# A change to a kernel

A Trainium2 kernel in Tile for eight cores. Each change is traced through the code before it is run; then its result is given, and at the end why.

## The inputs

From the reference program:

~~~python
kernel_name = 'mk_xattn_ffn_d1_seqx_r8_41d876'
~~~

The reference program's inputs, by name, type and shape, before any split over the cores:

~~~text
x: bfloat16 [4, 256, 256]
ctx_1024: bfloat16 [4, 256, 128]
L0_xattn_in_proj_w: bfloat16 [256, 128]
L0_xattn_conv_w: bfloat16 [256, 4]
L0_xattn_conv_b: bfloat16 [256]
L0_xattn_x_proj_w: bfloat16 [40, 256]
L0_xattn_dt_proj_w: bfloat16 [256, 8]
L0_xattn_dt_proj_b: bfloat16 [256]
L0_xattn_A_log: bfloat16 [256, 16]
L0_xattn_D: bfloat16 [256]
L0_ffn_wg: bfloat16 [8, 256]
L0_ffn_gate_w: bfloat16 [8, 256, 512]
L0_ffn_up_w: bfloat16 [8, 256, 512]
L0_ffn_down_w: bfloat16 [8, 512, 256]
L0_ffn_shared_gate_w: bfloat16 [256, 512]
L0_ffn_shared_up_w: bfloat16 [256, 512]
L0_ffn_shared_down_w: bfloat16 [512, 256]
~~~

## The kernel

This version passes the check below.

~~~python
import numpy as np
import ml_dtypes
import concourse.bass as bass
import concourse.tile as tile
from concourse import mybir
BF = mybir.dt.bfloat16
F32 = mybir.dt.float32
AF = mybir.ActivationFunctionType
ALU = mybir.AluOpType
GROUPS = [list(range(8))]
def input_shard_spec():
    return {
        "ctx_1024": (("core_b", "hbm"), None, None),
        "L0_xattn_dt_proj_w": ("core_a", None),
        "L0_xattn_dt_proj_b": ("core_a",),
        "L0_xattn_A_log": ("core_a", None),
        "L0_xattn_D": ("core_a",),
    }
def _consts():
    p = np.arange(128)
    m = np.arange(128)
    sel = (p[:, None, None] % 32 == 8 * np.arange(4)[None, :, None] + m[None, None, :] // 16)
    win = np.arange(248)[None, :] == 120 + m[:, None] // 16
    parts = [sel.reshape(128, 512), win]
    return np.concatenate([a.astype(np.float32) for a in parts], axis=1).astype(ml_dtypes.bfloat16)
def kernel(tc, ins, outs):
    nc = tc.nc
    x, ctx = ins["x"], ins["ctx_1024"]
    out = outs[0]
    c_sel = nc.inline_tensor(_consts(), name="kconst_b")
    with tc.sbuf_pool(name="c", bufs=1) as cp, tc.sbuf_pool(name="w", bufs=1) as wp, tc.sbuf_pool(
        name="s", bufs=1
    ) as sp, tc.psum_pool(name="pa", bufs=3) as pa, tc.psum_pool(name="pb", bufs=2) as pb, tc.psum_pool(
        name="pm", bufs=1
    ) as pm, tc.manual_schedule():
        body(tc, nc, ins, x, ctx, out, c_sel, cp, wp, sp, pa, pb, pm)
def body(tc, nc, ins, x, ctx, out, c_sel, cp, wp, sp, pa, pb, pm):
    V, S, G, T, Q = nc.vector, nc.scalar, nc.gpsimd, nc.tensor, nc.sync
    NU = 4
    cw = sp.tile([128, 2, 4], BF, name="cw")
    ipw = sp.tile([128, 2, 128], BF, name="ipw")
    ctxn = sp.tile([128, 2, 128], BF, name="ctxn")
    cvb = sp.tile([128, 2], BF, name="cvb")
    zr = sp.tile([128, 256], BF, name="zr")
    xk = [sp.tile([64, 256], BF, name=f"xk{c}") for c in range(2)]
    dtl = sp.tile([8, 256], BF, name="dtl")
    xbc = sp.tile([128, 2, 256], BF, name="xbc")
    dtw = sp.tile([128, 8], BF, name="dtw")
    alog = sp.tile([128, 16], BF, name="alog")
    dtb = sp.tile([128, 1], BF, name="dtb")
    dD = sp.tile([128, 1], BF, name="dD")
    wgn = sp.tile([8, 256], BF, name="wgn")
    csel = cp.tile([128, 760], BF, name="csel")
    ident = cp.tile([128, 128], BF, name="ident")
    id32 = cp.tile([128, 128], F32, name="id32")
    xpw = ins["L0_xattn_x_proj_w"]
    warm = cp.tile([128, 256], BF, name="warm")
    V.memset(warm[:], 0.0)
    S.preload_act_table_set("silu_and_others")
    Q.dma_start(out=cw[:], in_=ins["L0_xattn_conv_w"].rearrange("(k p) d -> p k d", p=128))
    Q.dma_start(out=ipw[:], in_=ins["L0_xattn_in_proj_w"].rearrange("(k p) d -> p k d", p=128))
    Q.dma_start(out=ctxn[:], in_=ctx[0].rearrange("(k p) d -> p k d", p=128))
    Q.dma_start(out=dtl[:], in_=xpw[0:8, :])
    for i in range(2):
        Q.dma_start(
            out=xbc[:, i, :], in_=xpw[8 + 16 * i : 24 + 16 * i, :].unsqueeze(0).to_broadcast([8, 16, 256])
        )
    Q.dma_start(out=csel[:], in_=c_sel[:, :])
    G.memset(ident[:], 0.0)
    G.affine_select(
        out=ident[:], in_=ident[:], compare_op=ALU.not_equal, fill=1.0, base=0, pattern=[[-1, 128]],
        channel_multiplier=1,
    )
    G.dma_start(out=cvb[:], in_=ins["L0_xattn_conv_b"].rearrange("(k p) -> p k", p=128))
    G.dma_start(out=dtw[:], in_=ins["L0_xattn_dt_proj_w"][:, :])
    G.dma_start(out=dtb[:], in_=ins["L0_xattn_dt_proj_b"][:].unsqueeze(1))
    G.dma_start(out=alog[:], in_=ins["L0_xattn_A_log"][:, :])
    G.dma_start(out=dD[:], in_=ins["L0_xattn_D"][:].unsqueeze(1))
    sel = csel[:, 0:512]
    win = csel[:, 512:760]
    gw = wp.tile([128, 9, 2, 512], BF, name="gw")
    uw = wp.tile([128, 9, 2, 512], BF, name="uw")
    dw = wp.tile([128, 9, 4, 256], BF, name="dw")
    def load(t, n, pat, e0, e1):
        if e0 == 8:
            Q.dma_start(out=t[:, 8], in_=ins[f"L0_ffn_shared_{n}_w"].rearrange(pat[2:], p=128))
        else:
            Q.dma_start(out=t[:, e0:e1], in_=ins[f"L0_ffn_{n}_w"][e0:e1].rearrange(pat, p=128))
    GP, DP = "e (k p) i -> p e k i", "e (k p) i -> p e k i"
    GP1, DP1 = "  (k p) i -> p k i", "  (k p) i -> p k i"
    load(gw, "gate", GP1, 8, 9)
    load(uw, "up", GP1, 8, 9)
    Q.dma_start(out=wgn[:], in_=ins["L0_ffn_wg"][:, :])
    pid = Q.partition_id()
    Q.dma_start(out=zr[:], in_=x.rearrange("b l c -> (b l) c")[bass.ds((pid % 4) * 256 + (pid // 4) * 128, 128), :])
    for c in range(2):
        Q.dma_start(out=xk[c][:], in_=x[:, bass.ds(pid * 16 + 128 * c, 16), :])
    for t, n in ((gw, "gate"), (uw, "up")):
        for e in range(0, 8 if n == "gate" else 6, 2):
            load(t, n, GP, e, e + 2)
    pwm = pm.tile([128, 256], F32, name="pwm", tag="po")
    def keep_warm(n):
        for _ in range(n):
            T.matmul(pwm[:], lhsT=warm[:, 0:128], rhs=warm[:], start=True, stop=True)
    keep_warm(10)
    ctxT = sp.tile([128, 259], BF, name="ctxT")
    V.memset(ctxT[:, 0:3], 0.0)
    eps = cp.tile([128, 1], F32, name="eps")
    nhalf = cp.tile([128, 1], F32, name="nhalf")
    V.memset(eps[:], 1e-5)
    V.memset(nhalf[:], -0.5)
    dA = [[sp.tile([128, 4, 130], F32, name=f"dA{c}{q}") for q in range(NU)] for c in range(2)]
    dBu = [[sp.tile([128, 4, 130], BF, name=f"dBu{c}{q}") for q in range(NU)] for c in range(2)]
    hs = [[sp.tile([128, 4, 130], F32, name=f"hs{c}{q}") for q in range(NU)] for c in range(2)]
    hc = [[sp.tile([128, 4, 128], BF, name=f"hc{c}{q}") for q in range(NU)] for c in range(2)]
    dub = [[sp.tile([128, 4, 128], BF, name=f"dub{c}{q}") for q in range(NU)] for c in range(2)]
    for c in range(2):
        for q in range(NU):
            V.memset(dA[c][q][:, :, 0:2], 0.0)
            V.memset(dBu[c][q][:, :, 0:2], 0.0)
    cw32 = sp.tile([128, 4], F32, name="cw32")
    diag = sp.tile([128, 2, 4, 128], BF, name="diag")
    wk = sp.tile([128, 2, 4, 128], BF, name="wk")
    V.tensor_copy(cw32[:], cw[:, 1, :])
    for i, k in ((0, 0), (0, 1), (0, 2), (0, 3), (1, 0)):
        V.tensor_scalar(
            out=diag[:, i, k, :], in0=ident[:], scalar1=cw[:, i, k : k + 1], scalar2=None, op0=ALU.mult
        )
    for k in range(1, 4):
        S.activation(diag[:, 1, k, :], ident[:], AF.Copy, scale=cw32[:, k : k + 1])
    vpid = V.partition_id()
    h = vpid // 4
    pw = [pa.tile([128, 512], F32, name="pw", tag="a") for _ in range(2)]
    pt = pb.tile([128, 2, 128], BF, name="pt", tag="b")
    wkf = wk[:].rearrange("p a k e -> p a (k e)")
    for k in range(4):
        T.matmul(pw[0][:, 128 * k : 128 * k + 128], lhsT=ipw[:, 0, :], rhs=diag[:, 0, k], start=True, stop=True)
    for i in range(2):
        T.transpose(pt[:, i, :], ctxn[:, i, :], ident[:])
    for k in range(4):
        T.matmul(pw[1][:, 128 * k : 128 * k + 128], lhsT=ipw[:, 1, :], rhs=diag[:, 1, k], start=True, stop=True)
    V.tensor_copy(wkf[:, 0, 0:256], pw[0][:, 0:256])
    S.copy(wkf[:, 0, 256:512], pw[0][:, 256:512])
    V.tensor_copy(ctxT[:, 3:259], pt[:].rearrange("p k d -> p (k d)"))
    S.copy(wkf[:, 1, 0:256], pw[1][:, 0:256])
    V.tensor_copy(wkf[:, 1, 256:512], pw[1][:, 256:512])
    pu = pa.tile([128, 2, 256], F32, name="pu", tag="a")
    ptd = pb.tile([8, 128], BF, name="ptd", tag="b")
    dtwT = sp.tile([8, 128], BF, name="dtwT")
    ptb = pm.tile([128, 4, 128], BF, name="ptb", tag="py")
    pwd = pm.tile([128, 2, 128], F32, name="pwd", tag="misc")
    wdt = sp.tile([128, 2, 128], BF, name="wdt")
    wbc = sp.tile([128, 2, 2, 128], BF, name="wbc")
    def conv(i):
        for k in range(4):
            T.matmul(pu[:, i, :], lhsT=wk[:, i, k, :], rhs=ctxT[:, k : k + 256], start=(k == 0), stop=(k == 3))
    T.transpose(ptd[:], dtw[:], ident[:])
    V.tensor_copy(dtwT[:], ptd[:])
    conv(0)
    conv(1)
    for k in range(2):
        T.matmul(pwd[:, k, :], lhsT=dtl[:, k * 128 : (k + 1) * 128], rhs=dtwT[:], start=True, stop=True)
    V.tensor_copy(wdt[:], pwd[:])
    for i in range(2):
        for k in range(2):
            T.transpose(ptb[:, 2 * i + k, :], xbc[:, i, k * 128 : (k + 1) * 128], ident[:])
    V.tensor_copy(wbc[:].rearrange("p a b c -> p (a b c)"), ptb[:].rearrange("p a b -> p (a b)"))
    u = sp.tile([128, 2, 256], BF, name="u")
    for i in range(2):
        S.activation(u[:, i, :], pu[:, i, :], AF.Silu, bias=cvb[:, i : i + 1])
    S.preload_act_table_set("natural_log_exp_and_others")
    A = sp.tile([128, 16], F32, name="A")
    S.activation(A[:], alog[:], AF.Exp)
    selA = sp.tile([128, 32, 16], BF, name="selA")
    um = sp.tile([128, 256], BF, name="um")
    pd = pb.tile([128, 256], F32, name="pd", tag="b")
    for k in range(2):
        T.matmul(pd[:], lhsT=wdt[:, k, :], rhs=u[:, k, :], start=(k == 0), stop=(k == 1))
    pbc = pa.tile([128, 2, 256], F32, name="pbc", tag="a")
    for i in range(2):
        for k in range(2):
            T.matmul(pbc[:, i, :], lhsT=wbc[:, i, k, :], rhs=u[:, k, :], start=(k == 0), stop=(k == 1))
    dm = sp.tile([128, 256], F32, name="dm")
    de = sp.tile([128, 256], F32, name="de")
    dl = sp.tile([128, 256], F32, name="dl")
    bc = sp.tile([128, 2, 256], BF, name="bc")
    delta = sp.tile([128, 256], BF, name="delta")
    du = sp.tile([128, 256], BF, name="du")
    CS = [slice(0, 128), slice(128, 256)]
    V.tensor_scalar(out=dm[:, CS[0]], in0=pd[:, CS[0]], scalar1=dtb[:], scalar2=40.0, op0=ALU.add, op1=ALU.min)
    V.tensor_copy(um[:], u[:].rearrange("p k l -> p (k l)")[:, bass.ds(h * 256, 256)])
    V.tensor_scalar(out=dm[:, CS[1]], in0=pd[:, CS[1]], scalar1=dtb[:], scalar2=40.0, op0=ALU.add, op1=ALU.min)
    S.activation(de[:, CS[0]], dm[:, CS[0]], AF.Exp)
    S.activation(dl[:, CS[0]], de[:, CS[0]], AF.Ln, bias=1.0)
    S.copy(bc[:, 0, :], pbc[:, 0, :])
    S.activation(de[:, CS[1]], dm[:, CS[1]], AF.Exp)
    S.activation(dl[:, CS[1]], de[:, CS[1]], AF.Ln, bias=1.0)
    V.tensor_tensor(
        selA[:], sel.rearrange("p (r n) -> p r n", n=16), A[:].unsqueeze(1).to_broadcast([128, 32, 16]), op=ALU.mult
    )
    S.copy(bc[:, 1, :], pbc[:, 1, :])
    for c in range(2):
        V.scalar_tensor_tensor(delta[:, CS[c]], pd[:, CS[c]], dtb[:], dl[:, CS[c]], op0=ALU.add, op1=ALU.max)
        V.tensor_tensor(du[:, CS[c]], delta[:, CS[c]], um[:, CS[c]], op=ALU.mult)
        if c == 0:
            zst = sp.tile([128, 6], F32, name="zst")
            zmv = sp.tile([128, 2], F32, name="zmv")
            zrs = sp.tile([128, 1], F32, name="zrs")
            V.bn_stats(zst[:], zr[:])
            V.bn_aggr(zmv[:], zst[:])
            G.tensor_tensor(zrs[:], zmv[:, 1:2], eps[:], op=ALU.add)
            G.tensor_tensor(zrs[:], zrs[:], nhalf[:], op=ALU.pow)
    units = [(c, q) for c in range(2) for q in range(NU)]
    def feed(c, q):
        cs = CS[c]
        qs = slice(32 * q, 32 * q + 32)
        pA = pa.tile([128, 4, 128], F32, name="pA", tag="a")
        pB = pb.tile([128, 4, 128], F32, name="pB", tag="b")
        for r in range(4):
            T.matmul(
                pA[:, r, :], lhsT=selA[qs, 8 * r : 8 * r + 8, :].rearrange("p a n -> p (a n)"), rhs=delta[qs, cs],
                start=True, stop=True,
            )
        for r in range(4):
            T.matmul(pB[:, r, :], lhsT=sel[qs, 128 * r : 128 * r + 128], rhs=du[qs, cs], start=True, stop=True)
        S.activation(dA[c][q][:, :, 2:130], pA[:], AF.Exp, scale=-1.0)
        if (c, q) == (0, 0):
            dub[0][0] = pB
        else:
            S.copy(dub[c][q][:], pB[:])
    def drive(c, q):
        V.tensor_tensor(
            dBu[c][q][:, :, 2:130], dub[c][q][:],
            bc[:, 0, CS[c]].unsqueeze(1).to_broadcast([128, 4, 128]), op=ALU.mult,
        )
    def scan(c, q, r0=0, r1=4):
        V.tensor_tensor_scan(
            hs[c][q][:, r0:r1].rearrange("p a l -> p (a l)"), dA[c][q][:, r0:r1].rearrange("p a l -> p (a l)"),
            dBu[c][q][:, r0:r1].rearrange("p a l -> p (a l)"), 0.0, op0=ALU.mult, op1=ALU.add,
        )
    def read(eng, c, q, r0, r1):
        eng.tensor_tensor(
            hc[c][q][:, r0:r1], hs[c][q][:, r0:r1, 2:130],
            bc[:, 1, CS[c]].unsqueeze(1).to_broadcast([128, r1 - r0, 128]), op=ALU.mult,
        )
    def readout(c, q, nv=0):
        if nv:
            read(V, c, q, 4 - nv, 4)
        read(G, c, q, 0, 4 - nv)
        if c == 0:
            S.copy(dBu[1][q][:, :, 1:2], hs[0][q][:, :, 129:130])
    pys = {}
    def fold(c, q):
        if q == 0:
            pys[c] = pm.tile([128, 128], F32, name="py", tag="py")
            T.matmul(pys[c][:], lhsT=diagD[:], rhs=um[:, CS[c]], start=True, stop=False)
        for r in range(4):
            g = 4 * q + r
            T.matmul(
                pys[c][:], lhsT=win[:, 120 - 8 * g : 248 - 8 * g], rhs=hc[c][q][:, r, :], start=False, stop=(g == 15)
            )
    X = [sp.tile([128, 8, 16], F32, name=f"X{c}") for c in range(2)]
    F = [sp.tile([128, 4, 256], BF, name=f"F{c}") for c in range(2)]
    sz = sp.tile([128, 256], F32, name="sz")
    diagD = sp.tile([128, 128], BF, name="diagD")
    yg = [sp.tile([128, 128], F32, name=f"yg{c}") for c in range(2)]
    def gate(c):
        V.tensor_tensor(yg[c][:], pys[c][:], sz[:, CS[c]], op=ALU.mult)
    open_cc = {}
    def ready(key, dst):
        cm = tc.collective(replica_groups=GROUPS, shared_outs=[dst], sems=1)
        open_cc[key] = (cm, cm.__enter__(), dst)
    def send(key, *parts, **pattern):
        cm, cc, dst = open_cc.pop(key)
        (rs,) = cc.sems
        n = 0
        for o, i in parts:
            n += cc.remote_dma_broadcast_einops(o, i, remote_sem=rs, **pattern)
        cc.wait_inc(rs, n, acquire=[dst])
        cm.__exit__(None, None, None)
    def exchange(c):
        send(("x", c), (X[c][:], yg[c][:]), rearrange="R p (S a) -> S p R a")
    feed(0, 0)
    drive(0, 0)
    feed(0, 1)
    scan(0, 0)
    zn = sp.tile([128, 256], F32, name="zn")
    ze = sp.tile([128, 256], F32, name="ze")
    zl = sp.tile([128, 256], F32, name="zl")
    zs = sp.tile([128, 256], F32, name="zs")
    G.tensor_scalar(out=zn[:], in0=zr[:], scalar1=zmv[:, 0:1], scalar2=zrs[:], op0=ALU.subtract, op1=ALU.mult)
    G.tensor_scalar(out=diagD[:], in0=ident[:], scalar1=dD[:], scalar2=None, op0=ALU.mult)
    readout(0, 0)
    feed(0, 2)
    drive(0, 1)
    drive(0, 2)
    scan(0, 1)
    feed(0, 3)
    readout(0, 1)
    drive(0, 3)
    scan(0, 2)
    S.activation(ze[:], zn[:], AF.Exp, scale=-1.0)
    S.activation(zl[:], ze[:], AF.Ln, bias=1.0)
    S.activation(zs[:], zl[:], AF.Exp, scale=-1.0)
    ready(("x", 0), X[0][:])
    G.tensor_tensor(sz[:, 0:128], zn[:, 0:128], zs[:, 0:128], op=ALU.mult)
    readout(0, 2)
    fold(0, 0)
    feed(1, 0)
    scan(0, 3)
    readout(0, 3, 2)
    fold(0, 1)
    feed(1, 1)
    drive(1, 0)
    fold(0, 2)
    scan(1, 0, 0, 2)
    fold(0, 3)
    feed(1, 2)
    gate(0)
    exchange(0)
    V.memset(uw[0:1, 6, 0, 0:1], 0.0)
    load(uw, "up", GP, 6, 8)
    load(dw, "down", DP1, 8, 9)
    for e in range(0, 6, 2):
        load(dw, "down", DP, e, e + 2)
    scan(1, 0, 2, 4)
    readout(1, 0)
    drive(1, 1)
    pwg = pb.tile([128, 2, 8], BF, name="pwg", tag="b")
    for k in range(2):
        T.transpose(pwg[:, k, :], wgn[:, k * 128 : (k + 1) * 128], ident[0:8, 0:8])
    wgT = sp.tile([128, 2, 8], F32, name="wgT")
    scan(1, 1)
    G.tensor_tensor(sz[:, 128:256], zn[:, 128:256], zs[:, 128:256], op=ALU.mult)
    V.tensor_copy(wgT[:], pwg[:])
    V.tensor_copy(id32[:], ident[:])
    feed(1, 3)
    ready(("x", 1), X[1][:])
    keep_warm(11)
    st = {}
    def ln_stats(c):
        ptx = pm.tile([64, 256], F32, name="ptx", tag="misc")
        Xk = X[c][:].rearrange("p (k b) a -> p k (b a)", k=2)
        for k in range(2):
            cols = slice(128 * k, 128 * k + 128)
            T.matmul(ptx[:, cols], lhsT=Xk[:, k, :], rhs=id32[:], is_transpose=True, start=True, stop=False)
            T.matmul(ptx[:, cols], lhsT=ident[0:64, 0:64], rhs=xk[c][:, cols], start=False, stop=True)
        s6 = sp.tile([64, 6], F32, name=f"s6{c}")
        mv = sp.tile([64, 2], F32, name=f"mv{c}")
        V.bn_stats(s6[:], ptx[:])
        V.bn_aggr(mv[:], s6[:])
        rstd = sp.tile([64, 1], F32, name=f"rstd{c}")
        if c == 0:
            S.activation(rstd[:], mv[:, 1:2], AF.Ln, bias=eps[0:64, :])
            S.activation(rstd[:], rstd[:], AF.Exp, scale=-0.5)
            S.preload_act_table_set("silu_and_others")
        else:
            G.tensor_tensor(rstd[:], mv[:, 1:2], eps[0:64, :], op=ALU.add)
            G.tensor_tensor(rstd[:], rstd[:], nhalf[0:64, :], op=ALU.pow)
        st[c] = dict(ptx=ptx, Xk=Xk, mv=mv, rstd=rstd)
    def residual(c):
        Xk = st[c]["Xk"]
        Xb = sp.tile([128, 2, 64], BF, name=f"Xb{c}")
        G.tensor_copy(Xb[:], Xk)
        st[c]["Xb"] = Xb
    def ln_apply(c):
        d = st[c]
        xt = sp.tile([64, 256], F32, name=f"xt{c}")
        V.tensor_scalar(
            out=xt[:], in0=d["ptx"][:], scalar1=d["mv"][:, 0:1], scalar2=d["rstd"][:], op0=ALU.subtract, op1=ALU.mult
        )
        st[c]["xt"] = xt
        pxh = pm.tile([128, 2, 64], F32, name="pxh", tag="misc")
        for k in range(2):
            T.transpose(pxh[:, k, :], xt[:, 128 * k : 128 * k + 128], id32[0:64, 0:64])
        st[c]["pxh"] = pxh
    def ln_copy(c):
        d = st[c]
        xt, pxh = d["xt"], d["pxh"]
        d["xb"] = xb = sp.tile([128, 2, 64], BF, name=f"xb{c}")
        d["xh"] = xh = sp.tile([128, 2, 64], F32, name=f"xh{c}")
        V.tensor_copy(xb[:], pxh[:])
        S.copy(xh[:], pxh[:])
        d["xtb"] = xtb = sp.tile([64, 256], BF, name=f"xtb{c}")
        G.tensor_copy(xtb[:], xt[:])
    def logits(c):
        d = st[c]
        pl = pm.tile([64, 8], F32, name="pl", tag="misc")
        d["pl"] = pl
        for k in range(2):
            T.matmul(pl[:], lhsT=d["xh"][:, k, :], rhs=wgT[:, k, :], start=(k == 0), stop=(k == 1))
    def route_a(c):
        d = st[c]
        pl = d["pl"]
        lg = pl
        m8 = sp.tile([64, 8], F32, name=f"m8{c}")
        V.max(m8[:], lg[:])
        nb = sp.tile([64, 1], F32, name=f"nb{c}")
        V.tensor_scalar(out=nb[:], in0=m8[:, 0:1], scalar1=m8[:, 1:2], scalar2=-0.5, op0=ALU.add, op1=ALU.mult)
        th = sp.tile([64, 8], F32, name=f"th{c}")
        S.activation(th[:], lg[:], AF.Tanh, bias=nb[:])
        d.update(lg=lg, m8=m8, th=th)
    def route_b(c):
        d = st[c]
        lg, m8, th = d["lg"], d["m8"], d["th"]
        mk = sp.tile([64, 8], F32, name=f"mk{c}")
        V.tensor_scalar(out=mk[:], in0=lg[:], scalar1=m8[:, 1:2], scalar2=0.5, op0=ALU.is_ge, op1=ALU.mult)
        we = sp.tile([64, 8], BF, name=f"we{c}")
        V.scalar_tensor_tensor(we[:], th[:], 1.0, mk[:], op0=ALU.add, op1=ALU.mult)
        wd = sp.tile([64, 8, 64], BF, name=f"wd{c}")
        d["wd"] = wd
        V.tensor_tensor(
            wd[:], ident[0:64, 0:64].unsqueeze(1).to_broadcast([64, 8, 64]),
            we[:].unsqueeze(2).to_broadcast([64, 8, 64]), op=ALU.mult,
        )
    def spread(c):
        d = st[c]
        d["xw"] = xw = sp.tile([128, 2, 8, 64], BF, name=f"xw{c}")
        for g in range(2):
            px = pb.tile([128, 2, 4, 64], F32, name="px", tag="b")
            for k in range(2):
                T.matmul(
                    px[:, k].rearrange("p e t -> p (e t)"), lhsT=d["xtb"][:, 128 * k : 128 * k + 128],
                    rhs=d["wd"][:, 4 * g : 4 * g + 4].rearrange("p e t -> p (e t)"), start=True, stop=True,
                )
            if g == 0:
                S.copy(xw[:, :, 0:4], px[:])
            else:
                V.tensor_copy(xw[:, :, 4:8], px[:])
    SETS = ([8], [0, 1], [2, 3], [4, 5], [6, 7])
    def up(c, j, gate_side):
        d = st[c]
        es = SETS[j]
        ne = len(es)
        pool, tag, wt = (pa, "a", gw) if gate_side else (pb, "b", uw)
        p = pool.tile([128, 2, 4, 64], F32, name="ph", tag=tag)
        for i, e in enumerate(es):
            for f in range(4):
                for k in range(2):
                    xr = d["xb"][:, k, :] if gate_side or e == 8 else d["xw"][:, k, e, :]
                    T.matmul(
                        p[:, i, f, :], lhsT=wt[:, e, k, 128 * f : 128 * f + 128], rhs=xr, start=(k == 0), stop=(k == 1)
                    )
        if gate_side:
            d["sg", j] = sg = sp.tile([128, 2, 4, 64], BF, name=f"sg{c}{j}")
            S.activation(sg[:, 0:ne], p[:, 0:ne], AF.Silu)
        else:
            d["at", j] = at = sp.tile([128, 2, 4, 64], BF, name=f"at{c}{j}")
            V.tensor_tensor(at[:, 0:ne], d["sg", j][:, 0:ne], p[:, 0:ne], op=ALU.mult)
    def start_out(c):
        d = st[c]
        d["po"] = po = pm.tile([128, 128], F32, name="po", tag="po")
        for k in range(2):
            T.matmul(
                po[64 * k : 64 * k + 64, :], lhsT=d["Xb"][:, k, :], rhs=ident[:], start=True, stop=False,
                skip_group_check=True,
            )
            T.matmul(
                po[64 * k : 64 * k + 64, :], lhsT=ident[0:64, 0:64], rhs=xk[c][:, 128 * k : 128 * k + 128],
                start=False, stop=False, skip_group_check=True,
            )
    def down(c, j):
        d = st[c]
        po = d["po"]
        for i, e in enumerate(SETS[j]):
            for f in range(4):
                for k in range(2):
                    T.matmul(
                        po[64 * k : 64 * k + 64, :], lhsT=d["at", j][:, i, f, :],
                        rhs=dw[:, e, f, 128 * k : 128 * k + 128],
                        start=False, stop=(e == 7 and f == 3), skip_group_check=True,
                    )
    def finish(c):
        po = st[c]["po"]
        fo = sp.tile([128, 128], BF, name=f"fo{c}")
        V.tensor_copy(fo[:], po[:])
        send(
            ("f", c),
            *[(F[c][:, :, 128 * k : 128 * k + 128], fo[64 * k : 64 * k + 64, :]) for k in range(2)],
            repeat="R (b a) c -> S (R a) b c", sizes={"b": 4},
        )
        Q.dma_start(out=out[:, 128 * c : 128 * c + 128, :].rearrange("b p c -> p b c"), in_=F[c][:])
    drive(1, 2)
    readout(1, 1)
    scan(1, 2)
    ln_stats(0)
    readout(1, 2)
    residual(0)
    keep_warm(5)
    drive(1, 3)
    fold(1, 0)
    fold(1, 1)
    keep_warm(1)
    ln_apply(0)
    scan(1, 3, 0, 1)
    ln_copy(0)
    scan(1, 3, 1, 4)
    up(0, 0, True)
    logits(0)
    readout(1, 3, 3)
    route_a(0)
    up(0, 1, True)
    fold(1, 2)
    up(0, 2, True)
    route_b(0)
    fold(1, 3)
    gate(1)
    exchange(1)
    V.memset(dw[0:1, 6, 0, 0:1], 0.0)
    load(dw, "down", DP, 6, 8)
    ready(("f", 0), F[0][:])
    up(0, 3, True)
    up(0, 4, True)
    start_out(0)
    spread(0)
    up(0, 0, False)
    up(0, 1, False)
    up(0, 2, False)
    ln_stats(1)
    residual(1)
    up(0, 3, False)
    up(0, 4, False)
    for j in range(2):
        down(0, j)
    ln_apply(1)
    ln_copy(1)
    for j in range(2, 4):
        down(0, j)
    logits(1)
    route_a(1)
    down(0, 4)
    route_b(1)
    finish(0)
    ready(("f", 1), F[1][:])
    up(1, 0, True)
    up(1, 1, True)
    up(1, 2, True)
    start_out(1)
    spread(1)
    up(1, 0, False)
    up(1, 1, False)
    up(1, 3, True)
    up(1, 2, False)
    up(1, 4, True)
    up(1, 3, False)
    up(1, 4, False)
    for j in range(5):
        down(1, j)
    finish(1)
~~~

## The check

Each version is built for the chip and then run in the instruction-level simulator with its race detector on. The run must end, and the outputs must be finite and agree with the reference within bounds. A version can fail by a data race, a semaphore race, a deadlock, NaN or inf, wrong values, a read of memory that it has not written, or a refusal by the build. The simulator fills memory that was never written with NaN and refuses most reads of bytes that still belong to an earlier tile. Tile gives a tile its slot at its first write; tiles of one tag take their slots in the order in which the code first writes them, while other ready work may be reordered; a deadlock over slots is found when the kernel is built.

## Change 1, to the kernel above

~~~diff
--- before.py
+++ after.py
@@ -67,8 +67,13 @@
         )
     Q.dma_start(out=csel[:], in_=c_sel[:, :])
     G.memset(ident[:], 0.0)
+    G.memset(id32[:], 0.0)
     G.affine_select(
         out=ident[:], in_=ident[:], compare_op=ALU.not_equal, fill=1.0, base=0, pattern=[[-1, 128]],
+        channel_multiplier=1,
+    )
+    G.affine_select(
+        out=id32[:], in_=id32[:], compare_op=ALU.not_equal, fill=1.0, base=0, pattern=[[-1, 128]],
         channel_multiplier=1,
     )
     G.dma_start(out=cvb[:], in_=ins["L0_xattn_conv_b"].rearrange("(k p) -> p k", p=128))
@@ -313,8 +318,10 @@
     feed(1, 1)
     drive(1, 0)
     fold(0, 2)
+    keep_warm(1)
     scan(1, 0, 0, 2)
     fold(0, 3)
+    keep_warm(3)
     feed(1, 2)
     gate(0)
     exchange(0)
@@ -330,13 +337,12 @@
     for k in range(2):
         T.transpose(pwg[:, k, :], wgn[:, k * 128 : (k + 1) * 128], ident[0:8, 0:8])
     wgT = sp.tile([128, 2, 8], F32, name="wgT")
+    V.tensor_copy(wgT[:], pwg[:])
+    keep_warm(4)
+    feed(1, 3)
     scan(1, 1)
+    ready(("x", 1), X[1][:])
     G.tensor_tensor(sz[:, 128:256], zn[:, 128:256], zs[:, 128:256], op=ALU.mult)
-    V.tensor_copy(wgT[:], pwg[:])
-    V.tensor_copy(id32[:], ident[:])
-    feed(1, 3)
-    ready(("x", 1), X[1][:])
-    keep_warm(11)
     st = {}
     def ln_stats(c):
         ptx = pm.tile([64, 256], F32, name="ptx", tag="misc")
@@ -355,8 +361,7 @@
             S.activation(rstd[:], rstd[:], AF.Exp, scale=-0.5)
             S.preload_act_table_set("silu_and_others")
         else:
-            G.tensor_tensor(rstd[:], mv[:, 1:2], eps[0:64, :], op=ALU.add)
-            G.tensor_tensor(rstd[:], rstd[:], nhalf[0:64, :], op=ALU.pow)
+            G.scalar_tensor_tensor(rstd[:], mv[:, 1:2], 1e-5, nhalf[0:64, :], op0=ALU.add, op1=ALU.pow)
         st[c] = dict(ptx=ptx, Xk=Xk, mv=mv, rstd=rstd)
     def residual(c):
         Xk = st[c]["Xk"]
@@ -423,10 +428,7 @@
                     px[:, k].rearrange("p e t -> p (e t)"), lhsT=d["xtb"][:, 128 * k : 128 * k + 128],
                     rhs=d["wd"][:, 4 * g : 4 * g + 4].rearrange("p e t -> p (e t)"), start=True, stop=True,
                 )
-            if g == 0:
-                S.copy(xw[:, :, 0:4], px[:])
-            else:
-                V.tensor_copy(xw[:, :, 4:8], px[:])
+            S.copy(xw[:, :, 4 * g : 4 * g + 4], px[:])
     SETS = ([8], [0, 1], [2, 3], [4, 5], [6, 7])
     def up(c, j, gate_side):
         d = st[c]
@@ -445,8 +447,12 @@
             d["sg", j] = sg = sp.tile([128, 2, 4, 64], BF, name=f"sg{c}{j}")
             S.activation(sg[:, 0:ne], p[:, 0:ne], AF.Silu)
         else:
-            d["at", j] = at = sp.tile([128, 2, 4, 64], BF, name=f"at{c}{j}")
-            V.tensor_tensor(at[:, 0:ne], d["sg", j][:, 0:ne], p[:, 0:ne], op=ALU.mult)
+            d["up", j] = p
+    def hidden(c, j):
+        d = st[c]
+        ne = len(SETS[j])
+        d["at", j] = at = sp.tile([128, 2, 4, 64], BF, name=f"at{c}{j}")
+        V.tensor_tensor(at[:, 0:ne], d["sg", j][:, 0:ne], d["up", j][:, 0:ne], op=ALU.mult)
     def start_out(c):
         d = st[c]
         d["po"] = po = pm.tile([128, 128], F32, name="po", tag="po")
@@ -480,52 +486,56 @@
             repeat="R (b a) c -> S (R a) b c", sizes={"b": 4},
         )
         Q.dma_start(out=out[:, 128 * c : 128 * c + 128, :].rearrange("b p c -> p b c"), in_=F[c][:])
+    ln_stats(0)
+    residual(0)
+    readout(1, 1)
+    keep_warm(3)
     drive(1, 2)
-    readout(1, 1)
-    scan(1, 2)
-    ln_stats(0)
+    fold(1, 0)
+    keep_warm(2)
+    ln_apply(0)
+    scan(1, 2, 0, 1)
+    ln_copy(0)
+    scan(1, 2, 1, 4)
     readout(1, 2)
-    residual(0)
-    keep_warm(5)
-    drive(1, 3)
-    fold(1, 0)
-    fold(1, 1)
-    keep_warm(1)
-    ln_apply(0)
-    scan(1, 3, 0, 1)
-    ln_copy(0)
-    scan(1, 3, 1, 4)
     up(0, 0, True)
     logits(0)
+    up(0, 1, True)
+    route_a(0)
+    drive(1, 3)
+    route_b(0)
+    fold(1, 1)
+    up(0, 2, True)
+    up(0, 3, True)
+    scan(1, 3)
+    start_out(0)
+    spread(0)
+    up(0, 4, True)
+    up(0, 0, False)
+    fold(1, 2)
+    up(0, 1, False)
     readout(1, 3, 3)
-    route_a(0)
-    up(0, 1, True)
-    fold(1, 2)
-    up(0, 2, True)
-    route_b(0)
     fold(1, 3)
     gate(1)
     exchange(1)
     V.memset(dw[0:1, 6, 0, 0:1], 0.0)
     load(dw, "down", DP, 6, 8)
     ready(("f", 0), F[0][:])
-    up(0, 3, True)
-    up(0, 4, True)
-    start_out(0)
-    spread(0)
-    up(0, 0, False)
-    up(0, 1, False)
+    hidden(0, 0)
+    hidden(0, 1)
     up(0, 2, False)
+    hidden(0, 2)
+    up(0, 3, False)
+    hidden(0, 3)
+    up(0, 4, False)
     ln_stats(1)
     residual(1)
-    up(0, 3, False)
-    up(0, 4, False)
-    for j in range(2):
+    hidden(0, 4)
+    for j in range(3):
         down(0, j)
     ln_apply(1)
     ln_copy(1)
-    for j in range(2, 4):
-        down(0, j)
+    down(0, 3)
     logits(1)
     route_a(1)
     down(0, 4)
@@ -535,15 +545,17 @@
     up(1, 0, True)
     up(1, 1, True)
     up(1, 2, True)
+    spread(1)
+    up(1, 3, True)
     start_out(1)
-    spread(1)
     up(1, 0, False)
+    hidden(1, 0)
     up(1, 1, False)
-    up(1, 3, True)
-    up(1, 2, False)
+    hidden(1, 1)
     up(1, 4, True)
-    up(1, 3, False)
-    up(1, 4, False)
+    for j in range(2, 5):
+        up(1, j, False)
+        hidden(1, j)
     for j in range(5):
         down(1, j)
     finish(1)
~~~

### Trace

1. Hunks in diff order.
 - Preamble: `id32` is now built on GpSimd by a memset and an `affine_select` (SBUF, 128x128 fp32).
 - Chunk-1 start: `keep_warm(1)` and `keep_warm(3)` are added around `fold(0, 3)` (tile `pwm`, tag "po").
 - Router weights: the `wgT` copy, `keep_warm(4)` and `feed(1, 3)` move before `scan(1, 1)`; `ready(("x", 1))` follows the scan; the old `id32` copy and `keep_warm(11)` go.
 - `ln_stats`, c=1: two GpSimd ops become one `G.scalar_tensor_tensor`.
 - `spread`: both halves are copied by ScalarE.
 - `up`: the multiply moves into a new `hidden`; the PSUM tile is kept as `d["up", j]` (tag "b", two slots).
 - Chunk-0 tail and chunk-1 tail: reordered; `scan(1, 2)` is now split and `scan(1, 3)` is whole.

2. `id32`. `G.memset(id32[:], 0.0)` then `affine_select` with `not_equal`, fill 1.0, pattern `[[-1, 128]]`, multiplier 1: p - m is zero only on the diagonal, so the diagonal becomes 1.0, as with `ident`. The Trainium skill on GPSIMD warns that consecutive Pool instructions are no barrier between Q7 cores; Tile generates the semaphores for this tracked dependence, and each core keeps its own partitions anyway. The first reader is `ln_stats(0)`, far later. Nothing else wrote `id32`, so removing the V copy loses nothing.

3. Does any `keep_warm` write `pwm` after its "po" slot has gone to `po`? The calls in order are 10, 1, 3, 4, 3, 2; the last stands before `ln_apply(0)`, and `start_out(0)` comes after `scan(1, 3)`. So `pwm` ends before `po` is first written. `pwm` is never read, and both users are TensorE. Closed.

4. Tag "b" near `feed(1, 3)`. The sequence is pB(1,1), pB(1,2), pwg, pB(1,3). `pwg` needs pB(1,1) free: `S.copy(dub[c][q][:], pB[:])` in `feed(1, 1)` does that. pB(1,3) needs pB(1,2) free: again an S.copy issued earlier. `V.tensor_copy(wgT[:], pwg[:])` stands after `drive(1, 1)`, which needs `dub[1][1]`. No cycle.
 - `scan(1, 1)` needs `dA[1][1]`, `dBu[1][1]` and the carry written by `readout(0, 1)`, all earlier.

5. `ready(("x", 1))`. `X[1]` has no access before it; its only sender call is `exchange(1)`, still later, and its first reader `ln_stats(1)` comes after that. `open_cc` holds the key when `send` pops it. `ready(("f", 0))` still follows `exchange(1)`, and `finish(0)` follows it. All eight cores trace the same order.

6. ScalarE table sets. `ln_stats(0)` uses Ln and Exp and then preloads `silu_and_others`. Is an Exp issued after it? `feed(1, 3)` holds the last Exp for `dA` and is before it; chunk-1 readouts do no activation; c=1 `rstd` is on GpSimd. Afterwards only Silu, Tanh and copies run. Closed.

7. `G.scalar_tensor_tensor(rstd[:], mv[:, 1:2], 1e-5, nhalf[0:64, :], op0=ALU.add, op1=ALU.pow)` gives (var + 1e-5) ** -0.5, the value of the two removed lines. All operands are SBUF fp32, [64, 1], starting at partition 0, and no PSUM is involved. `nhalf` is written at the start. The passing code uses add and pow on GpSimd only in `tensor_tensor`; the Trainium skill does not say whether GpSimd takes this combined form. This stays as a residual build risk.

8. Chunk-1 recurrence. Is `scan(1, 2, 0, 1)` plus `scan(1, 2, 1, 4)` equal to one scan? Each row has 130 columns; dA columns 0 and 1 are zero, so state is reset at each row and column 1 takes the carry from `dBu[...][:, :, 1:2]`. A start of 0.0 at row 1 is equal. `drive(1, 2)` precedes it, `drive(1, 3)` precedes `scan(1, 3)`.
 - `readout(1, 3, 3)` reads rows 1 to 3 on V and row 0 on G, filling all of `hc[1][3]` before `fold(1, 3)`.
 - Folds: `fold(1, 0)` follows `readout(1, 0)`; `fold(1, 1)` follows `readout(1, 1)`; `fold(1, 2)` follows `readout(1, 2)`. The "py" slot for chunk 1 was released by `gate(0)`. Only g = 0 sees the start, only g = 15 the stop, and other PE work between them lies in other banks.

9. Tag "misc", one slot: pwd, ptx0, pxh0, pl0, ptx1, pxh1, pl1. ptx0 is last read by the `tensor_scalar` in `ln_apply(0)`, before the pxh0 transposes. pxh0 is read in `ln_copy(0)`, before `logits(0)`. pl0 is read by max, Tanh and the `is_ge` of `route_b(0)`, all before `ln_stats(1)`. The same chain holds for c=1. Closed.

10. Tag "b" with delayed `hidden`. Chunk 0: px0, px1, ph0, ph1, ph2, ph3, ph4. px0 and px1 are released by the two S copies. ph0 and ph1 then hold both slots while PE does `fold(1, 2)` and `fold(1, 3)`. Does V reach `hidden(0, 0)` without PE needing a third slot? V before it has `readout(1, 3, 3)`, `gate(1)` and a memset; `gate(1)` needs `fold(1, 3)`, which stands before `up(0, 2, False)` on PE and needs no "b" slot. So V gets there.
 - Middle trip: `up(0, 2, False)` takes ph0's slot after `hidden(0, 0)`; `up(0, 3, False)` takes ph1's after `hidden(0, 1)`.
 - Last: `up(0, 4, False)` takes ph2's after `hidden(0, 2)`. V then meets `bn_stats` of `ln_stats(1)` before `hidden(0, 4)`; ptx1 needs `X[1]` and "misc", not a "b" slot. PE's next "b" use is `spread(1)`, after `hidden(0, 4)` in order.
 - Chunk 1: spread's two tiles, then up/hidden pairs; never more than one unconsumed ph at an up call. Closed.

11. Tag "a", three slots: `up(0, 0..4, True)` is released by each Silu. Could ScalarE stall in the spread copies while PE waits for it? PE order is up 0 to 3 gate, `start_out(0)`, `spread(0)`, up 4 gate. `up(0, 3, True)` needs Silu 0, which on S stands before the spread copies. The spread matmuls need `wd` (V, `route_b(0)`, before `scan(1, 3)`) and `xtb` (G, before `readout(1, 2)`). No cycle. In chunk 1, `up(1, 3, True)` follows `spread(1)` and needs Silu(1, 0), which precedes the copies.

12. Names and data. `up(0, 0, False)` is e = 8 and reads `xb`; from j = 1 `xw` is read, after `spread`, whose two S copies fill experts 0 to 7. Every `hidden(c, j)` follows both its gate Silu and its up: `up(1, 4, True)` precedes the loop that calls `hidden(1, 2)` to `hidden(1, 4)`. `down(0, 0..2)` follows `hidden(0, 2)`, `down(0, 3)` follows `hidden(0, 3)`, and `down(0, 4)` follows the load of experts 6 and 7.
 - `start_out(0)` reads `Xb` from `residual(0)`; `start_out(1)` takes "po" after the `fo` copy in `finish(0)`.

13. Bank sharing: tags take 3 + 2 + 3 = 8 one-bank slots, unchanged. Each live tile has its own bank, so the later V reads of `d["up", j]` share no bank with PE's next writes. Bytes in SBUF do not grow.

14. Weighing. No certain fault was found. The riskiest new access is the late read of `d["up", j]` with two "b" slots, closed because `hidden(0, 0)` and `hidden(0, 1)` stand before `up(0, 2, False)` and need nothing after it. The remaining doubt is the build's acceptance of the fused GpSimd instruction in step 7. The forecast is a pass.

Verdict before the run: it passes the check (chance of passing: 83 in 100).

### Result

The version was refused by the build.

~~~text
ValueError: I-803: Engine Pool is invalid for TensorScalarPtr instruction. Must be DVE. A scalar_tensor_tensor runs only on the Vector engine (DVE), and the compiler refuses the program. Use nc.vector.scalar_tensor_tensor
~~~

## Trying a fix

Step 7 left this open as a build risk. I-803 names engine Pool and TensorScalarPtr: that is `G.scalar_tensor_tensor(rstd[:], mv[:, 1:2], 1e-5, nhalf[0:64, :], ...)`, the only scalar_tensor_tensor on `G`. The removed pair of `G.tensor_tensor` ops supplies the same value on the same engine, in forms the passing version built.

~~~diff
--- before.py
+++ after.py
@@ -362,5 +362,6 @@
             S.preload_act_table_set("silu_and_others")
         else:
-            G.scalar_tensor_tensor(rstd[:], mv[:, 1:2], 1e-5, nhalf[0:64, :], op0=ALU.add, op1=ALU.pow)
+            G.tensor_tensor(rstd[:], mv[:, 1:2], eps[0:64, :], op=ALU.add)
+            G.tensor_tensor(rstd[:], rstd[:], nhalf[0:64, :], op=ALU.pow)
         st[c] = dict(ptx=ptx, Xk=Xk, mv=mv, rstd=rstd)
     def residual(c):
~~~

No Pool scalar_tensor_tensor remains; the other calls of that name are on `V`. The restored pair is the passing version's, with `eps` and `nhalf` still written at the start, and it takes no new tile. What remains is what the refusal may have hidden: the two "b" slots held until `hidden`, the one "misc" slot, and the reordered folds. Recounting the slot orders shows no cycle, so a pass is likely. Chance of passing: 86 in 100.

The patched version passed the check.

The run confirms that the refused call was the build's objection, and that the reordering, with the restored pair, passes the check; the patched version was not run on a chip. The patch cures the fault for the check. It gives up the fusion of two GpSimd instructions into one, a small part of the change. The code shows no other place to mend. No run tested each remaining hunk alone.

## Why change 1 failed

The deciding rule is in the message's text: a `scalar_tensor_tensor` "runs only on the Vector engine (DVE)". Shapes and memory play no part, since every tensor operand is an SBUF fp32 access of 64 partitions and one column, and the arithmetic is sound. Before the change, the add and the pow of `rstd` and `zrs` on `G` were separate `tensor_tensor` instructions, which the build accepts.

On a chip. The build refuses this version, so no program exists and nothing reaches a chip.

The trace in hindsight. Step 7 reached the right line and checked value, dtype, memory and start partition, but never established that the engine takes the instruction. It left a "residual build risk", and step 14 kept the doubt and forecast a pass at 83.

The printed code gave a strong hint but not the rule. The passing kernel calls `scalar_tensor_tensor` only on `V`, while every add-then-pow on `G` is two `tensor_tensor` instructions, with the tiles `eps` and `nhalf` as their second operands. The two-operation `G.tensor_scalar` that makes `zn` shows that fused GpSimd work of another kind builds, so that success could not vouch for this instruction.

Step 8 has a false detail: it says that only g = 0 sees the start, yet in `fold` the `start=True` is on the `diagD` matmul that precedes g = 0, and every `win` matmul has `start=False`. The conclusion does not depend on it. Step 10 also has one: it says that `ph0` and `ph1` hold both "b" slots while PE does `fold(1, 2)` and `fold(1, 3)`, yet `fold(1, 2)` stands before `up(0, 1, False)`, which writes `ph1`, so both are held only from there through `fold(1, 3)`. Its conclusion stands too. The patched version carries the remaining reordering unchanged.

To carry over. When a change fuses GpSimd instructions or moves one between engines, check that the engine accepts that exact instruction: a `scalar_tensor_tensor` is refused on Pool, though here `tensor_tensor` with the same two operations, add and pow, builds there.
